# A change to a kernel

A Trainium2 kernel in raw Bass. Each change is traced through the code before it is run; then its result is given, and at the end why.

## The kernel

This version passes the check below. Parts that the changes do not touch are left out, as marked.

~~~python
from contextlib import ExitStack
import concourse.bass as bass
from concourse import mybir
F32 = mybir.dt.float32
BF16 = mybir.dt.bfloat16
F32R = mybir.dt.float32r
U32 = mybir.dt.uint32
ALU = mybir.AluOpType
ACT = mybir.ActivationFunctionType
AX = mybir.AxisListType
P = 128
NB = 16
CTX = 96
GB = 4
# ... lines 15 to 19 left out
NC0 = 10
G0 = E0 + 1
def wait(eng, sem, value):
    if isinstance(value, int) and value <= 0:
        return
    eng.wait_ge(sem, value)
# ... lines 26 to 30 left out
    def sem(self, name):
        self.phase_sems.append(self.nc.alloc_semaphore(name))
        return self.phase_sems[-1]
# ... lines 34 to 39 left out
class At:
    def __init__(self, n, par, pairs):
        self.n, self.par, self.pairs = n, par, pairs
    def __add__(self, k):
        return At(self.n + k, (self.par + k) % 2, self.pairs + (self.par + k) // 2)
    def __sub__(self, k):
        return self + -k
    def inside(self):
        return not isinstance(self.n, int) or 0 <= self.n < NB
def pipeline(eng, body):
    for n in range(-2, 2):
        body(At(n, n % 2, n // 2))
    with eng.Fori(1, NB // 2 - 1) as k:
        body(At(2 * k, 0, k))
        body(At(2 * k + 1, 1, k))
    for n in range(NB - 2, NB + 1):
        body(At(n, n % 2, n // 2))
def follows(g):
    return not isinstance(g, int) or g > 0
def loop_groups(eng, body):
    body(0)
# ... lines 61 to 67 stand in the diff
    nq = heads // 4
    hb = max(1, nt // 4)
    small = hd < 64
    scale = float(hd) ** -0.5
    sc, tr, ov = K.bank[2:4], K.bank[4:6], K.bank[6:8]
    if cross:
        order = {"v": 0, "x": 1, "k": 0, "q": 1, "o": 0}
    else:
        order = {"k": 0, "v": 1, "o": 0, "x": 1, "q": 0} if hb == 1 else {"k": 0, "v": 0, "o": 0, "x": 1, "q": 0}
    def bank_of(use, n=0):
        return K.bank[order[use] + n]
    with ExitStack() as ctx:
        def sb(n, shape, dt=F32):
            return ctx.enter_context(nc.sbuf_tensor(f"{name}_{n}", shape, dt))
        def sem(n):
            return K.sem(f"{name}_{n}")
        st, mv, ve, rs = sb("st", [P, 6]), sb("mv", [P, 2]), sb("ve", [P, 1]), sb("rs", [P, 1])
        carrier, carriers = sb("carrier", [P, 1]), sb("carriers", [P, 4, 2])
# ... lines 86 to 92 stand in the diff
        pT = sb("pT", [P, 2, 4, P])
        oT = sb("oT", [P, nt, P])
        negmax, total, rtotal = sb("negmax", [P, 4, 4]), sb("total", [P, 4, 4]), sb("rtotal", [P, 4, 4])
        stats, rooted = sem("stats"), sem("rooted")
# ... lines 97 to 103 stand in the diff
            sem(n) for n in ("p_turned", "attended", "o_kept", "projected", "added"))
        p_kept = [sem("p_kept0"), sem("p_kept1")]
        block = ctx.enter_context(nc.Block())
        def quad(b, j):
            return nq * b.n + j
        def slot(b, j):
            return j if nq == 4 else 2 * b.par + j
        def kept_p(b, j):
            return (nq // 2) * b.n + j // 2 + 1
        def last_use(eng, use, b):
            if cross:
                {"v": lambda: (wait(eng, added, b.n - 2), keys(eng, b)), "x": lambda: wait(eng, q_kept, b.n),
                 "k": lambda: wait(eng, v_kept, b.n), "q": lambda: None,
                 "o": lambda: (keys(eng, b + 3), wait(eng, v_kept, min_seq(b.n + 3)))}[use]()
            elif hb == 1:
                {"k": lambda: wait(eng, q_kept, min_seq(b.n + 1)), "v": lambda: wait(eng, x_turned, min_seq(b.n + 1)),
                 "o": lambda: keys(eng, b + 2), "x": lambda: wait(eng, v_kept, b.n),
                 "q": lambda: (wait(eng, added, b.n - 2), keys(eng, b - 1))}[use]()
            else:
                {"k": lambda: wait(eng, q_kept, 2 * min_seq(b.n + 1)), "v": lambda: keys(eng, b),
                 "o": lambda: wait(eng, v_kept, 2 * min_seq(b.n + 3)), "x": lambda: wait(eng, v_kept, 2 * b.n),
                 "q": lambda: (wait(eng, added, b.n - 2), wait(eng, v_kept, 2 * b.n - 1),
                               wait(eng, x_turned, b.n + 1))}[use]()
        def min_seq(n):
            return min(n, NB) if isinstance(n, int) else n
# ... lines 129 to 136 stand in the diff
                stats_x(b + 2)
                turn_p(b, 0)
                make_k(b + 1)
                spread_k(b + 1, 0)
                attend(b - 1, 3)
                score(b, 3)
                spread_k(b + 1, 1)
                norm_x(b + 2)
                turn_p(b, 1)
                make_v(b + 1)
                attend(b, 0)
                score(b + 1, 0)
                spread_k(b + 1, 2)
                turn_p(b, 2)
                project(b - 1)
                turn_x(b + 2)
                attend(b, 1)
                score(b + 1, 1)
                spread_k(b + 1, 3)
                turn_p(b, 3)
                make_q(b + 2)
                attend(b, 2)
            else:
                score(b + 1, 0)
                stats_x(b + 2)
                turn_p(b, 0)
                make_v(b + 1)
                norm_x(b + 2)
                attend(b - 1, 1)
                score(b + 1, 1)
                turn_x(b + 2)
                turn_p(b, 1)
                make_k(b + 2)
                make_q(b + 2)
                attend(b, 0)
                project(b - 1)
        def run(eng, **steps):
            def checked(step):
                return (lambda b, *j: b.inside() and step(b, *j)) if step else (lambda *_: None)
# ... lines 176 to 181 stand in the diff
            ops.tensor_tensor(kblk[:, b.par, heads4, :], kT[:, b.par, :].unsqueeze(1).to_broadcast([P, 4, P]),
                              K.headmask[:, heads4].unsqueeze(2).to_broadcast([P, 4, P]), ALU.mult).then_inc(k_spread[j % 2], 1)
        @block.tensor
        def _(pe):
            def turn_x(b):
                wait(pe, normed, b.n + 1)
                last_use(pe, "x", b)
                pe.transpose(bank_of("x")[:, 0:P], xn[:, :], K.ident[:, :]).then_inc(turned, 1)
            def make_q(b):
                wait(pe, x_turned, b.n + 1)
                last_use(pe, "q", b)
                for n in range(hb):
                    for t in range(4 * n, min(4 * n + 4, nt)):
                        mm = pe.matmul(bank_of("q", n)[:, (t % 4) * P:(t % 4 + 1) * P],
                                       wq[:, t * P:(t + 1) * P], xT[:, b.par, :], start=True, stop=True)
                    mm.then_inc(q_made, 1)
            def make_k(b):
                if cross:
                    wait(pe, ctx_loaded[b.par], 16 * (b.pairs + 1))
                else:
                    wait(pe, x_turned, b.n + 1)
                last_use(pe, "k", b)
                for n in range(hb):
                    for t in range(4 * n, min(4 * n + 4, nt)):
                        mm = pe.matmul(bank_of("k", n)[:, (t % 4) * P:(t % 4 + 1) * P],
                                       wk[:, t * P:(t + 1) * P], cb[:, b.par, :], start=True, stop=True)
                    mm.then_inc(k_made, 1)
            def make_v(b):
                width = min(512, nt * P)
                last_use(pe, "v", b)
                for n in range(hb):
                    pe.matmul(bank_of("v", n)[:, 0:width], cb[:, b.par, :],
                              wv[:, n * 512:n * 512 + width], start=True, stop=True).then_inc(v_made, 1)
            def score(b, j):
                s = sc[j % 2]
                wait(pe, q_kept, hb * (b.n + 1))
# ... lines 218 to 224 stand in the diff
                if small:
                    mm = pe.matmul(s[:, :], qT[:, b.par, 0, :], kblk[:, b.par, 4 * j:4 * j + 4, :],
# ... lines 227 to 234 stand in the diff
                wait(pe, p_kept[j % 2], kept_p(b, j) - 1)
                for h in range(4):
                    mm = pe.transpose(tr[j % 2][:, h * P:(h + 1) * P], p[:, slot(b, j), h, :], K.ident[:, :])
                mm.then_inc(p_turned, 1)
            def attend(b, j):
                wait(pe, p_kept[j % 2], kept_p(b, j))
                if j == 0:
                    wait(pe, v_kept, hb * (b.n + 1))
                    wait(pe, o_kept, hb * b.n)
                for h in range(4 * j, 4 * j + 4):
                    if small:
                        mm = pe.matmul(ov[0][:, 0:P], v[:, b.par, h * P:(h + 1) * P], pT[:, j % 2, h % 4, :],
                                       start=h == 0, stop=h == heads - 1)
                    else:
                        t, r = h // 2, h % 2
                        mm = pe.matmul(ov[t // 4][64 * r:64 * r + 64, (t % 4) * P:(t % 4 + 1) * P],
                                       v[:, b.par, h * 64:(h + 1) * 64], pT[:, j % 2, h % 4, :],
                                       start=True, stop=True)
                mm.then_inc(attended, 1)
            def project(b):
                wait(pe, o_kept, hb * (b.n + 1))
# ... lines 256 to 259 left out
                for t in range(nt):
                    mm = pe.matmul(o, oT[:, t, :], wo[:, t, :], start=t == 0, stop=bo is None and t == nt - 1)
                if bo is not None:
                    mm = pe.matmul(o, K.ones[0:1, :], bo[0:1, :], start=False, stop=True)
                mm.then_inc(projected, 1)
            for s, n in weights:
                pe.wait_ge(s, n)
            run(pe, make_k=make_k, make_v=make_v, make_q=make_q, turn_x=turn_x, project=project, score=score,
                turn_p=turn_p, attend=attend)
        @block.vector
        def _(dve):
            def stats_x(b):
                if isinstance(b.n, int) and b.n < NB - 2:
# ... lines 273 to 282 left out
            def norm_x(b):
                wait(dve, rooted, b.n + 1)
                wait(dve, turned, b.n)
                nc.vector.tensor_scalar(xn[:, :], K.x[:, seq(b.n), :].rearrange("p a d -> p (a d)"),
                                        mv[:, 0:1], rs[:, 0:1], ALU.subtract, ALU.mult).then_inc(normed, 1)
            def turn_x(b):
                wait(dve, turned, b.n + 1)
                nc.vector.tensor_copy(xT[:, b.par, :], bank_of("x")[:, 0:P]).then_inc(x_turned, 1)
            def make_q(b):
                for n in range(hb):
# ... lines 293 to 313 stand in the diff
            def make_v(b):
                wait(dve, attended, nq * (b.n - 1))
                for n in range(hb):
                    wait(dve, v_made, hb * b.n + n + 1)
                    src = bank_of("v", n)
                    if small:
                        dst = v[:, b.par, :].rearrange("p (h s) -> p h s", s=136)[:, :, 0:hd]
                        nc.vector.tensor_copy(dst, src[:, 0:P].rearrange("p (h d) -> p h d", h=heads)).then_inc(v_kept, 1)
                    else:
                        nc.vector.tensor_copy(v[:, b.par, n * 512:(n + 1) * 512], src[:, :]).then_inc(v_kept, 1)
# ... lines 324 to 326 left out
            def score(b, j):
                wait(dve, scored, quad(b, j) + 1)
                if masked_max:
# ... lines 330 to 345 left out
            def turn_p(b, j):
# ... lines 347 to 353 left out
            def project(b):
                wait(dve, projected, b.n + 1)
                xb = K.x[:, seq(b.n), :].rearrange("p a d -> p (a d)")
                nc.vector.tensor_tensor(xb, bank_of("o")[:, 0:P], xb, ALU.add).then_inc(added, 1)
            for s, n in weights:
                dve.wait_ge(s, n)
            run(dve, **({"spread_k": spread_k} if small else {}), stats_x=stats_x, norm_x=norm_x, turn_x=turn_x, make_q=make_q, make_k=make_k, make_v=make_v,
                score=score, turn_p=turn_p, project=project)
        @block.gpsimd
        def _(pool):
            def stats_x(b):
                wait(pool, stats, 3 * b.n + 3)
                nc.gpsimd.tensor_tensor(rs[:, :], ve[:, :], K.mhalf[:, 0:1], ALU.pow).then_inc(rooted, 1)
            def score(b, j):
                if not j and not (b - 1).inside():
                    return
                b, j = (b, j - 1) if j else (b - 1, nq - 1)
                divide(b, j)
# ... lines 372 to 377 stand in the diff
                nc.gpsimd.tensor_tensor(q, q, rtotal[:, slot(b, j), :].unsqueeze(2).to_broadcast([P, 4, P]),
                                        ALU.mult).then_inc(scaled, 1)
            def turn_p(b, j):
                if isinstance(b.n, int) and b.n == NB - 1 and j == nq - 2:
# ... lines 382 to 390 stand in the diff
                for to, source, loaded in later:
                    sp.dma_start(to, source).then_inc(loaded, 16)
        if cross:
            @block.sync
            def _(sp):
                def make_k(b):
                    wait(sp, v_made, b.n - 1)
                    sp.dma_start(cb[:, b.par, :], ctxT[:, seq(b.n), :].rearrange("p a d -> p (a d)")).then_inc(ctx_loaded[b.par], 16)
                run(sp, make_k=make_k)
        @block.scalar
        def _(act):
            def score(b, j):
                wait(act, maxed, quad(b, j) + 1)
                wait(act, p_turned, quad(b, j) - 3)
                for h in range(4):
                    at = p[:, slot(b, j), h, :]
                    source = at if masked_max else sc[j % 2][:, h * P:(h + 1) * P]
                    e = nc.scalar.activation(at, source, ACT.Exp, scale=-1.0 if masked_max else 1.0,
                                             bias=negmax[:, slot(b, j), h:h + 1],
                                             accum_out=total[:, slot(b, j), h:h + 1])
                e.then_inc(exped, 1)
# ... lines 412 to 420 stand in the diff
                    wait(act, attended, quad(b, j) - 1)
                    nc.scalar.activation(pT[:, 1, :, :].rearrange("p h q -> p (h q)"), tr[1][:, :],
                                         ACT.Copy).then_inc(p_kept[1], 1)
            def attend(b, j):
# ... lines 425 to 428 left out
                for n in range(hb):
                    w = min(4, nt)
                    dst = oT[:, 4 * n:4 * n + w, :].rearrange("p t d -> p (t d)")
                    if small:
                        nc.scalar.activation(dst, ov[n][:, 0:w * P], ACT.Identity, bias=bv[:, 0:1]).then_inc(o_kept, 1)
                    else:
# ... lines 435 to 441 stand in the diff
        n = tensors[0].shape[-1] // NG
        yield [t[:, g * n:(g + 1) * n] for t in tensors]
def normalise(K, name, xT=None, split=None, logits=None, wr=None, n=0, weights=(), weights_split=(),
              weights_high=(), thirds=None):
    nc = K.nc
    W = GB * P
    turned_ps, product_ps, logit_ps = K.bank[0:2], K.bank[2:4], K.bank[4:6]
    with ExitStack() as ctx:
        def sb(s, shape, dt=F32):
            return ctx.enter_context(nc.sbuf_tensor(f"{name}_{s}", shape, dt))
        def sem(s):
            return K.sem(f"{name}_{s}")
        st, mv = sb("st", [P, NB, 6]), sb("mv", [P, NB, 2])
        ve, rs, xn = sb("ve", [P, NB]), sb("rs", [P, NB]), sb("xn", [P, 2, GB, P])
# ... lines 456 to 465 left out
        def _(pe):
            for s, c in weights:
                pe.wait_ge(s, c)
            for g in range(NG + 2 if split else NG):
                if g < NG:
# ... lines 471 to 474 left out
                    for i in range(GB):
                        mm = pe.transpose(turned_ps[g % 2][:, i * P:(i + 1) * P], xn[:, g % 2, i, :], K.ident[:, :])
                    mm.then_inc(turned, 1)
# ... lines 478 to 483 left out
                if split and r >= 0:
                    pe.wait_ge(product_kept, r + 1)
                    wait(pe, saved, r - 1)
                    for i in range(GB):
                        mm = pe.transpose(logit_ps[r % 2][:, 32 * i:32 * i + n],
                                          product[:, r % 2, i * P:(i + 1) * P], K.ident[0:n, 0:n])
                    mm.then_inc(product_turned, 1)
        @block.vector
        def _(dve):
            for k, group in enumerate((range(GB), range(GB, NB))):
                cols = slice(group[0], group[-1] + 1)
                for b in group:
                    last = nc.vector.bn_stats(st[:, b, :], K.x[:, b, :])
                last.then_inc(stats, 1)
                dve.wait_ge(stats, 3 * k + 1)
                for b in group:
                    last = nc.vector.bn_aggr(mv[:, b, :], st[:, b, :])
                last.then_inc(stats, 1)
                dve.wait_ge(stats, 3 * k + 2)
                nc.vector.tensor_scalar(ve[:, cols], mv[:, cols, 1], EPS, None, ALU.add).then_inc(stats, 1)
            for g in range(NG + 3 if split else NG):
                if g < NG:
                    dve.wait_ge(rooted, 1 if g == 0 else 2)
                    wait(dve, turned, g - 1)
                    for i in range(GB):
                        b = GB * g + i
                        last = nc.vector.tensor_scalar(xn[:, g % 2, i, :], K.x[:, b, :], mv[:, b, 0:1],
                                                       rs[:, b:b + 1], ALU.subtract, ALU.mult)
                    last.then_inc(normed, 1)
# ... lines 513 to 524 left out
        def _(act):
            for s, c in weights:
                act.wait_ge(s, c)
            for g in range(NG):
                for w, high, _ in pieces(weights_split, g):
                    nc.scalar.activation(high, w, ACT.Copy).then_inc(high_made, 1)
# ... lines 531 to 537 left out
                nc.scalar.activation(to, turned_ps[g % 2][:, :], ACT.Copy).then_inc(kept, 1)
                if split:
                    nc.scalar.activation(split[0][:, g * W:(g + 1) * W], turned_ps[g % 2][:, :],
                                         ACT.Copy).then_inc(parted_high, 1)
        @block.gpsimd
        def _(pool):
# ... lines 544 to 549 left out
            for g in range(NG):
# ... lines 551 to 554 left out
                if split:
                    pool.wait_ge(parted_high, g + 1)
                    cols = slice(g * W, (g + 1) * W)
                    nc.gpsimd.tensor_tensor(split[1][:, cols], xg[:, g % 2, :], split[0][:, cols].bitcast(F32),
                                            ALU.subtract).then_inc(parted_low, 1)
# ... lines 560 to 572 left out
def part_matmul(pe, out, a, b, start=True, stop=True):
    pe.matmul(out, a[0], b[0], start=start, stop=False)
    pe.matmul(out, a[0], b[1], start=False, stop=False)
    return pe.matmul(out, a[1], b[0], start=False, stop=stop)
def route(K, name, logits, gates, experts, shared, gT, weights_split=(), casts=()):
    nc = K.nc
    E = experts
    with ExitStack() as ctx:
        def sb(s, shape, dt=F32):
            return ctx.enter_context(nc.sbuf_tensor(f"{name}_{s}", shape, dt))
        def sem(s):
            return K.sem(f"{name}_{s}")
        e, prob = sb("e", [P, NB, E]), sb("prob", [P, NB, E])
        z, mx, tot = sb("z", [P, NB]), sb("mx", [P, NB]), sb("tot", [P, NB])
        top, idx, idxf = sb("top", [P, NB, 8]), sb("idx", [P, NB, 8], U32), sb("idxf", [P, NB, 8])
# ... lines 588 to 598 left out
        def _(act):
# ... lines 600 to 603 left out
            else:
                nc.scalar.activation(e[:, :, :], logits[:, :, :], ACT.Exp, scale=-1.0).then_inc(exped, 1)
            for w, high, _ in weights_split:
                nc.scalar.activation(high, w, ACT.Copy).then_inc(weights_high, 1)
# ... lines 608 to 610 left out
        def _(dve):
# ... lines 612 to 616 left out
            if shared:
                link(nc.vector.tensor_reduce(mx[:, :], logits[:, :, 0:E], AX.X, ALU.max))
                nc.vector.tensor_tensor(e[:, :, :], logits[:, :, 0:E], over(mx[:, :]), ALU.subtract).then_inc(shifted, 1)
# ... lines 620 to 627 left out
            for b in range(NB):
                last = nc.vector.max(top[:, b, :], prob[:, b, :])
            link(last)
            for b in range(NB):
                last = nc.vector.max_index(idx[:, b, :], top[:, b, :], prob[:, b, :])
# ... lines 633 to 641 left out
            last = nc.vector.tensor_tensor(gates[:, :, 0:E], hot0[:, :, :], over(mx[:, :]), ALU.mult)
            if shared:
                link(nc.vector.tensor_scalar(z[:, :], z[:, :], 1.0, None, ALU.add))
                last = nc.vector.reciprocal(gates[:, :, E], z[:, :])
            last.then_inc(routed, 1)
# ... lines 647 to 661 left out
        def _(pe):
            pe.wait_ge(chain, CHAIN)
            for g in range(NG):
                wait(pe, kept, g - 1)
                for i in range(GB):
                    mm = pe.transpose(turned_ps[g % 2][:, i * P:(i + 1) * P], parts[:, GB * g + i, :], K.identb[:, :])
                mm.then_inc(turned, 1)
def shared_mixture(K, name, gT, w_gate, w_up, w_down, sel):
    nc = K.nc
    gate_ps, up_ps, spread_ps, down_ps, out_ps = K.bank[0:2], K.bank[2:4], K.bank[4:6], K.bank[6], K.bank[7]
    W = GB * P
    with ExitStack() as ctx:
        def sb(s, shape, dt=F32):
            return ctx.enter_context(nc.sbuf_tensor(f"{name}_{s}", shape, dt))
        def sem(s):
            return K.sem(f"{name}_{s}")
        silu, prod, hidden = sb("silu", [P, 2, W]), sb("prod", [P, 2, W]), sb("hidden", [P, 2, W])
        high, low = sb("high", [P, 2, W], F32R), sb("low", [P, 2, W], F32R)
# ... lines 680 to 685 left out
        def before(eng, sem, g, c, k):
            wait(eng, sem, NC0 * g + c - k + 1)
        @block.tensor
        def _(pe):
            def up(g, c):
# ... lines 691 to 693 left out
                part_matmul(pe, gate_ps[c % 2][:, :], [w[:, cols] for w in w_gate], xg).then_inc(gated, 1)
                before(pe, produced, g, c, 2)
                part_matmul(pe, up_ps[c % 2][:, :], [w[:, cols] for w in w_up], xg).then_inc(raised, 1)
# ... lines 697 to 699 left out
            def down(g, c):
# ... lines 701 to 703 left out
                part_matmul(pe, down_ps[:, :], [w[:, c, :] for w in w_down],
                            [high[:, c % 2, :], low[:, c % 2, :]], start=c == 0, stop=c == NC0 - 1).then_inc(multiplied, 1)
            def turn(g):
                wait(pe, y_kept, g + 1)
                for i in range(GB):
                    mm = pe.transpose(out_ps[:, i * P:(i + 1) * P], yT[:, i * P:(i + 1) * P], K.ident[:, :])
                mm.then_inc(y_turned, 1)
            def group(g):
# ... lines 712 to 724 left out
        def _(act):
            def keep_y(g):
                wait(act, multiplied, NC0 * (g + 1))
                nc.scalar.activation(yT[:, :], down_ps[:, :], ACT.Copy).then_inc(y_kept, 1)
            def group(g):
# ... lines 730 to 738 left out
        def _(dve):
# ... lines 740 to 743 left out
            def group(g):
                for c in range(NC0):
# ... lines 746 to 748 left out
                    nc.vector.tensor_tensor(prod[:, c % 2, :], silu[:, c % 2, :], up_ps[c % 2][:, :],
                                            ALU.mult).then_inc(produced, 1)
# ... lines 751 to 763 left out
        def _(pool):
            def group(g):
                for c in range(NC0):
                    before(pool, parted_high, g, c, 0)
                    before(pool, multiplied, g, c, 2)
                    nc.gpsimd.tensor_tensor(low[:, c % 2, :], hidden[:, c % 2, :], high[:, c % 2, :].bitcast(F32),
                                            ALU.subtract).then_inc(parted_low, 1)
            loop_groups(pool, group)
def mixture(K, name, gT, w1, b1, w2, b2, sel, out, stored):
    nc = K.nc
    W = GB * P
    NT = 32
    up_ps, spread_ps, down_ps, out_ps = K.bank[0:4], K.bank[4:6], K.bank[6], K.bank[7]
    with ExitStack() as ctx:
        def sb(s, shape, dt=F32):
            return ctx.enter_context(nc.sbuf_tensor(f"{name}_{s}", shape, dt))
        def sem(s):
            return K.sem(f"{name}_{s}")
        geluT, hidden = sb("geluT", [P, 4, W]), sb("hidden", [P, 4, W])
        high, low = sb("high", [P, 4, W], F32R), sb("low", [P, 4, W], F32R)
# ... lines 784 to 789 left out
        def before(eng, sem, g, c, k):
            wait(eng, sem, NT * g + c - k + 1)
        @block.tensor
        def _(pe):
            def up(g, c):
                e = c // 4
                before(pe, gelued, g, c, 4)
                part_matmul(pe, up_ps[c % 4][:, :], [w[:, c * P:(c + 1) * P] for w in w1],
                            [x[:, bass.ds(g * W, W)] for x in K.xsplit]).then_inc(raised, 1)
# ... lines 799 to 811 left out
            def turn(g):
                wait(pe, y_kept, g + 1)
                for i in range(GB):
                    mm = pe.transpose(out_ps[:, i * P:(i + 1) * P], yT[:, i * P:(i + 1) * P], K.ident[:, :])
                mm.then_inc(y_turned, 1)
            def group(g):
# ... lines 818 to 830 left out
        def _(act):
            def keep_y(g):
                wait(act, multiplied, NT * (g + 1))
                nc.scalar.activation(yT[:, :], down_ps[:, :], ACT.Copy).then_inc(y_kept, 1)
            def group(g):
# ... lines 836 to 845 left out
        def _(dve):
# ... lines 847 to 850 left out
            def weigh(g, c):
# ... lines 852 to 855 left out
                nc.vector.tensor_tensor(hidden[:, c % 4, :], geluT[:, c % 4, :], spread_ps[c // 4 % 2][:, :],
                                        ALU.mult).then_inc(weighed, 1)
            def part(g, c):
                before(dve, weighed, g, c, 0)
                before(dve, multiplied, g, c, 4)
                nc.vector.tensor_copy(high[:, c % 4, :], hidden[:, c % 4, :]).then_inc(parted_high, 1)
            def group(g):
# ... lines 863 to 870 left out
        def _(pool):
            def group(g):
                for c in range(NT):
                    before(pool, parted_high, g, c, 0)
                    before(pool, multiplied, g, c, 4)
                    nc.gpsimd.tensor_tensor(low[:, c % 4, :], hidden[:, c % 4, :], high[:, c % 4, :].bitcast(F32),
                                            ALU.subtract).then_inc(parted_low, 1)
# ... lines 878 to 885 left out
def standardised_attention(K, name, xT, wq, wk, wv, wo, weights=(), weights_low=()):
    nc = K.nc
    W = GB * P
# ... lines 889 to 891 left out
    with ExitStack() as ctx:
        def sb(s, shape, dt=F32):
            return ctx.enter_context(nc.sbuf_tensor(f"{name}_{s}", shape, dt))
        def sem(s):
            return K.sem(f"{name}_{s}")
        qT, kT, v = sb("qT", [P, W]), sb("kT", [P, W]), sb("v", [P, 2, W])
# ... lines 898 to 901 left out
        q_made, k_made, v_made, q_kept, k_kept, v_kept = (
            sem(s) for s in ("q_made", "k_made", "v_made", "q_kept", "k_kept", "v_kept"))
# ... lines 904 to 910 left out
        def part(t, i):
            return t[..., i * P:(i + 1) * P]
        def run(step, *parts):
            for g in range(-1, NG + 2):
                step(g, *((lambda n, f=f: f(n) if 0 <= n < NG else None) for f in parts))
        @block.tensor
        def _(pe):
            def project_in(g):
                cols = slice(g * W, (g + 1) * W)
                context = K.ctxT[:, GB * g:GB * (g + 1), :]
                wait(pe, q_kept, g)
                pe.matmul(q_ps[:, :], wq, xT[:, cols], start=True, stop=True).then_inc(q_made, 1)
                wait(pe, k_kept, g)
                pe.matmul(k_ps[:, :], wk, context.rearrange("p i t -> p (i t)"), start=True, stop=True).then_inc(k_made, 1)
            def project_v(g):
                context = K.ctxT[:, GB * g:GB * (g + 1), :]
                wait(pe, v_kept, g)
                for i in range(GB):
                    mm = pe.matmul(part(v_ps, i), context[:, i, :], wv, start=True, stop=True)
                mm.then_inc(v_made, 1)
            def score(g):
                pe.wait_ge(q_kept, g + 1)
                pe.wait_ge(k_kept, g + 1)
                wait(pe, exped, g - 1)
                for i in range(GB):
                    mm = pe.matmul(part(score_ps[g % 2], i), part(qT, i), part(kT, i), start=True, stop=True)
                mm.then_inc(scored, 1)
# ... lines 938 to 943 left out
            def turn_p(g):
                pe.wait_ge(scaled, g + 1)
                wait(pe, added, g)
                for i in range(GB):
                    mm = pe.transpose(part(turned_ps, i), part(p[:, g % 2, :], i), K.ident[:, :])
                mm.then_inc(turned, 1)
            def attend(g):
                pe.wait_ge(p_kept, g + 1)
                wait(pe, o_kept, g)
                for i in range(GB):
                    mm = pe.matmul(part(attended_ps, i), part(v[:, g % 2, :], i), part(pT, i), start=True, stop=True)
                mm.then_inc(attended, 1)
            def project(g):
                pe.wait_ge(o_kept, g + 1)
                for i in range(GB):
                    mm = pe.matmul(part(out_ps, i), part(oT, i), wo, start=True, stop=True)
                mm.then_inc(projected, 1)
# ... lines 961 to 973 left out
        def _(act):
# ... lines 975 to 982 left out
            def keep_in(g):
                act.wait_ge(q_made, g + 1)
                wait(act, scored, g)
                nc.scalar.activation(qT[:, :], q_ps[:, :], ACT.Copy).then_inc(q_kept, 1)
                act.wait_ge(k_made, g + 1)
                nc.scalar.activation(kT[:, :], k_ps[:, :], ACT.Copy).then_inc(k_kept, 1)
            def keep_p(g):
                act.wait_ge(turned, g + 1)
                wait(act, attended, g)
                nc.scalar.activation(pT[:, :], turned_ps[:, :], ACT.Copy).then_inc(p_kept, 1)
            def keep_o(g):
                act.wait_ge(attended, g + 1)
                wait(act, projected, g)
                nc.scalar.activation(oT[:, :], attended_ps[:, :], ACT.Copy).then_inc(o_kept, 1)
# ... lines 997 to 1003 left out
        def _(dve):
# ... lines 1005 to 1009 left out
            def keep_v(g):
                dve.wait_ge(v_made, g + 1)
                wait(dve, attended, g - 1)
                nc.vector.tensor_copy(v[:, g % 2, :], v_ps[:, :]).then_inc(v_kept, 1)
            def scale(g):
# ... lines 1015 to 1017 left out
                nc.vector.tensor_tensor(p4, p4, rtot[:, g % 2, :].unsqueeze(2).to_broadcast([P, GB, P]),
                                        ALU.mult).then_inc(scaled, 1)
            def average(g):
                dve.wait_ge(scored, g + 1)
                for i in range(GB):
                    last = nc.vector.bn_stats(st[:, i, :], part(score_ps[g % 2], i))
                link(last)
                for i in range(GB):
                    last = nc.vector.bn_aggr(mv[:, i, :], st[:, i, :])
# ... lines 1027 to 1041 left out
            def find_shift(g):
# ... lines 1043 to 1045 left out
                nc.vector.tensor_tensor(shift[:, g % 2, :], negmax[:, g % 2, :], rs[:, g % 2, :], ALU.mult).then_inc(shifted, 1)
# ... lines 1047 to 1053 left out
            run(step, average, scale, add, deviate, find_shift, keep_v)
        @block.gpsimd
        def _(pool):
            for g in range(NG):
                pool.wait_ge(varied, g + 1)
                nc.gpsimd.tensor_tensor(rs[:, g % 2, :], ve[:, g % 2, :], K.mhalf[:, 0:GB], ALU.pow).then_inc(rooted, 1)
                for w, high, low in pieces(weights_low, g):
                    nc.gpsimd.tensor_tensor(low, w, high.bitcast(F32), ALU.subtract)
def decoder(nc, A, out, phases=7):
    K = Shared(nc)
    with ExitStack() as ctx:
        def sb(n, shape, dt=F32):
            return ctx.enter_context(nc.sbuf_tensor(n, shape, dt))
        def sem(n):
            return ctx.enter_context(nc.semaphore(n))
        K.bank = [ctx.enter_context(nc.psum_tensor(f"bank{i}", [P, 512], F32)) for i in range(8)]
        K.x = sb("x_sb", [P, NB, P])
        K.ctxT = sb("ctxT_sb", [P, NB, P])
        K.ident, K.identb = sb("ident_sb", [P, P]), sb("identb", [P, P], BF16)
        K.mask, K.maskb = sb("mask_sb", [P, P]), sb("maskb", [P, 4, P], BF16)
# ... lines 1074 to 1080 stand in the diff
        sel0, sel1 = sb("sel0", [P, NC0 * P], BF16), sb("sel1", [P, E1 * P], BF16)
        b2, b2_rest = sb("b2", [P, 3 * P], BF16), sb("b2_rest", [P, P])
        K.x_loaded = [sem(f"x_loaded{g}") for g in range(NG)]
        consts_loaded = sem("consts_loaded")
        stored = sem("stored")
        w, loaded = {}, {}
        attn1 = ctx.enter_context(ExitStack())
        layer0 = ctx.enter_context(ExitStack())
        attn0 = ctx.enter_context(ExitStack())
        with nc.Block() as block:
            groups = {"self0": ["a_w", "a_b", "a_bo"], "cross0": ["c_wq", "c_wkv", "c_wo", "c_bo"],
                      "ffn0": ["f_wr", "f_wgu", "f_wd", "f_sel"], "self1": ["s_wqkv", "s_wo"],
                      "cross1": ["t_wqo", "t_wkv"], "ffn1": ["m_wr", "m_w1", "m_b1", "m_w2", "m_b2", "m_sel"]}
            for gname, scope in (("cross1", ctx), ("ffn1", ctx), ("self1", attn1), ("self0", layer0),
                                 ("cross0", layer0), ("ffn0", layer0)):
                loaded[gname] = (sem(f"loaded_{gname}"), 16 * len(groups[gname]))
# ... lines 1097 to 1103 stand in the diff
                for g in range(NG):
                    sp.dma_start(K.x[:, GB * g:GB * (g + 1), :],
                                 A["x"][GB * g:GB * (g + 1), :, :].rearrange("b t d -> t b d")).then_inc(K.x_loaded[g], 16)
            @block.scalar
            def _(act):
                for n, t in (("ident", K.ident), ("mask", K.mask), ("headmask", K.headmask), ("iota", K.iota)):
                    act.dma_start(t[:, :], A[n]).then_inc(consts_loaded, 16)
                for n in groups["self0"]:
                    act.dma_start(w[n][:, :], A[n]).then_inc(loaded["self0"][0], 16)
            @block.gpsimd
            def _(pool):
                nc.gpsimd.memset(v_small[:, :, :], 0.0)
# ... lines 1116 to 1122 left out
                nc.vector.tensor_copy(K.maskb[:, :, :], K.mask[:, :].unsqueeze(1).to_broadcast([P, 4, P]))
        later = [(w[n][:, :], A[n], loaded[g][0]) for g in ("cross0", "ffn0", "self1", "cross1", "ffn1") for n in groups[g]]
        later.append((K.ctxT[:, :, :], A["ctxT"], loaded["cross1"][0]))
        loaded["cross1"] = (loaded["cross1"][0], loaded["cross1"][1] + 16)
        a = w["a_w"]
# ... lines 1128 to 1148 stand in the diff
                route(K, "route0", logits0, gates0, E0, True, gT, casts=[(sel0[:, :], w["f_sel"][:, :])],
                      weights_split=[(w["f_wd"][:, :], d[0][:, :], d[1][:, :])])
                K.clear()
                shared_mixture(K, "ffn0", gT, [t[:, 0:NC0 * P] for t in gu], [t[:, NC0 * P:2 * NC0 * P] for t in gu],
                               [tiles(t, NC0) for t in d], sel0)
                K.clear()
        layer0.close()
        if phases > 3:
            s = w["s_wqkv"]
            attention(K, "self1", 16, 64, True, s[:, 0:1024], s[:, 1024:2048], s[:, 2048:3072],
                      tiles(w["s_wo"], 8), weights=[loaded["self1"]], kblk=kblk, masked_max=True)
            K.clear()
        attn1.close()
        if phases > 4:
            with ExitStack() as scope:
                def part(n, width):
                    return [scope.enter_context(nc.sbuf_tensor(f"{n}_{k}", [P, width], F32R)) for k in ("high", "low")]
                w1, w2 = part("m_w1", 4 * E1 * P), part("m_w2", 4 * E1 * P)
                with nc.sbuf_tensor("xT_sb", [P, NB * P], F32) as xT:
                    normalise(K, "norm_cross1", xT, weights=[loaded["ffn1"]],
                              weights_high=[(w["m_w1"][:, :], w1[0][:, :]), (w["m_w2"][:, :], w2[0][:, :])])
                    K.clear()
                    t, r = w["t_wqo"], w["t_wkv"]
                    standardised_attention(K, "cross1", xT, t[:, 0:P], r[:, 0:P], r[:, P:2 * P], t[:, P:2 * P],
                                           weights=[loaded["cross1"]],
                                           weights_low=[(w["m_w1"][:, :], w1[0][:, :], w1[1][:, :]),
# ... lines 1175 to 1180 stand in the diff
                    K.clear()
                    route(K, "route1", logits1, gates1, E1, False, gT, casts=[(sel1[:, :], w["m_sel"][:, :])])
                    K.clear()
                    mixture(K, "ffn1", gT, w1, w["m_b1"], [tiles(t, 32) for t in w2], b2, sel1, out, stored)
                    K.clear()
        if phases < 6:
            with nc.Block() as block:
                @block.sync
                def _(sp):
                    for gname, (q, n) in loaded.items():
# ... lines 1191 to 1193 left out
def layout(inputs):
    import numpy as np
    I = {k: np.asarray(v) for k, v in inputs.items()}
    def rows(a):
# ... lines 1198 to 1244 left out
~~~

## The check

Each version is built for the chip and then run in the instruction-level simulator with its race detector on. The run must end, and the outputs must be finite and agree with the reference within bounds. A version can fail by a data race, a semaphore race, a deadlock, NaN or inf, wrong values, a read of memory that it has not written, or a refusal by the build. The simulator fills memory that was never written with NaN and refuses most reads of bytes that still belong to an earlier tile.

## Change 1, to the kernel above

~~~diff
--- before.py
+++ after.py
@@ -61,7 +61,7 @@
     with eng.Fori(1, NG) as g:
         body(g)
 def attention(K, name, heads, hd, causal, wq, wk, wv, wo, bq=None, bk=None, bv=None, bo=None,
-              p_on_act=False, ctxT=None, weights=(), later=(), kblk=None, v=None, clean=None,
+              p_on_act=False, ctxT=None, weights=(), later=(), kblk=None, v=None, clean=(),
               masked_max=False):
     nc, cross = K.nc, ctxT is not None
     nt = heads * hd // P
@@ -86,7 +86,8 @@
         xn, xT = sb("xn", [P, P]), sb("xT", [P, 2, P])
         kT = sb("kT", [P, 2, P]) if small else None
         cb = sb("cb", [P, 2, P]) if cross else xT
-        qT = sb("qT", [P, 2, nt, P])
+        qT = sb("qT", [P, 2, nt, P]) if small else [sb(f"q_{k}", [P, 2, nt, P], F32R) for k in ("high", "low")]
+        k_whole = None if small else sb("k_whole", [P, nt, P])
         kblk = sb("kblk", [P, 2, heads, P]) if small else kblk
         v = v if small else sb("v", [P, 2, nt * P])
         p = sb("p", [P, 4, 4, P])
@@ -97,7 +98,8 @@
         normed, turned, x_turned = sem("normed"), sem("turned"), sem("x_turned")
         ctx_loaded = [sem("ctx_loaded0"), sem("ctx_loaded1")]
         q_made, k_made, v_made = sem("q_made"), sem("k_made"), sem("v_made")
-        q_kept, k_kept, k_kept2, v_kept = sem("q_kept"), sem("k_kept"), sem("k_kept2"), sem("v_kept")
+        q_kept, k_kept, v_kept = sem("q_kept"), sem("k_kept"), sem("v_kept")
+        q_high, k_high, k_low = sem("q_high"), sem("k_high"), sem("k_low")
         k_spread = [sem("k_spread0"), sem("k_spread1")]
         scored, maxed, exped, inverted, scaled = (sem(n) for n in ("scored", "maxed", "exped", "inverted", "scaled"))
         p_turned, attended, o_kept, projected, added = (
@@ -129,8 +131,6 @@
         def keys(eng, b):
             n = min_seq(b.n + 1)
             wait(eng, k_kept, hb * n)
-            if not small:
-                wait(eng, k_kept2, hb * n)
         def body(b, make_k, spread_k, make_v, make_q, turn_x, project, score, turn_p, attend, stats_x, norm_x):
             if nq == 4:
                 score(b, 2)
@@ -176,6 +176,10 @@
             names = ("make_k", "spread_k", "make_v", "make_q", "turn_x", "project", "score", "turn_p", "attend", "stats_x", "norm_x")
             assert set(steps) <= set(names)
             pipeline(eng, lambda b: body(b, **{n: checked(steps.get(n)) for n in names}))
+        def halves(b, n, r):
+            rows = slice(64 * r, 64 * r + 64)
+            return [k_whole[rows, 4 * n:4 * n + 4, :]] + [
+                k[rows, b.par, 8 * n:8 * n + 8, :].rearrange("p (t r) d -> p t r d", r=2)[:, :, r, :] for k in kblk]
         def spread_keys(eng, ops, b, j):
             wait(eng, k_kept, b.n + 1)
             heads4 = slice(4 * j, 4 * j + 4)
@@ -218,7 +222,7 @@
                 if small:
                     wait(pe, k_spread[j % 2], 2 * b.n + j // 2 + 1)
                 else:
-                    keys(pe, b)
+                    wait(pe, k_low, hb * b.n + (j // 2 if hb == 2 else 0) + 1)
                 wait(pe, maxed if masked_max else exped, quad(b, j) - 1)
                 if causal and not masked_max:
                     pe.matmul(s[:, :], K.identb[:, :], K.maskb[:, :], start=True, stop=False)
@@ -227,8 +231,8 @@
                                    start=not causal, stop=True)
                 else:
                     for t in range(2 * j, 2 * j + 2):
-                        mm = pe.matmul(s[:, (t % 2) * 256:(t % 2 + 1) * 256], qT[:, b.par, t, :],
-                                       kblk[:, b.par, 2 * t:2 * t + 2, :], start=True, stop=True)
+                        mm = part_matmul(pe, s[:, (t % 2) * 256:(t % 2 + 1) * 256], [q[:, b.par, t, :] for q in qT],
+                                         [k[:, b.par, 2 * t:2 * t + 2, :] for k in kblk])
                 mm.then_inc(scored, 1)
             def turn_p(b, j):
                 wait(pe, scaled, quad(b, j) + 1)
@@ -293,21 +297,27 @@
                     wait(dve, q_made, hb * b.n + n + 1)
                     w = min(4, nt)
                     src = bank_of("q", n)[:, 0:w * P]
-                    dst = qT[:, b.par, 4 * n:4 * n + w, :].rearrange("p t d -> p (t d)")
                     if small:
+                        dst = qT[:, b.par, :, :].rearrange("p t d -> p (t d)")
                         nc.vector.tensor_scalar(dst, src, bq[:, 0:1], scale, ALU.add, ALU.mult).then_inc(q_kept, 1)
                     else:
-                        nc.vector.tensor_scalar(dst, src, scale, None, ALU.mult).then_inc(q_kept, 1)
+                        high, low = (q[:, b.par, 4 * n:4 * n + w, :].rearrange("p t d -> p (t d)") for q in qT)
+                        wait(dve, q_high, hb * b.n + n + 1)
+                        nc.vector.scalar_tensor_tensor(out=low, in0=src, scalar=scale, in1=high.bitcast(F32),
+                                                       op0=ALU.mult, op1=ALU.subtract).then_inc(q_kept, 1)
             def make_k(b):
                 for n in range(hb):
-                    wait(dve, k_made, hb * b.n + n + 1)
-                    src = bank_of("k", n)
                     if small:
+                        wait(dve, k_made, hb * b.n + n + 1)
+                        src = bank_of("k", n)
                         wait(dve, k_spread[1], 2 * (b.n - 1))
                         nc.vector.tensor_scalar(kT[:, b.par, :], src[:, 0:P], bk[:, 0:1], None, ALU.add).then_inc(k_kept, 1)
                     else:
-                        dst = kblk[0:64, b.par, 8 * n:8 * n + 8, :].rearrange("p (t r) d -> p t r d", r=2)[:, :, 0, :]
-                        nc.vector.tensor_copy(dst, src[0:64, :].rearrange("p (t d) -> p t d", t=4)).then_inc(k_kept, 1)
+                        wait(dve, k_kept, hb * b.n + n + 1)
+                        for r in range(2):
+                            whole, high, _ = halves(b, n, r)
+                            last = nc.vector.tensor_copy(high, whole)
+                        last.then_inc(k_high, 1)
             def spread_k(b, j):
                 if j % 2 == 0:
                     spread_keys(dve, nc.vector, b, j)
@@ -372,6 +382,13 @@
             def spread_k(b, j):
                 if j % 2:
                     spread_keys(pool, nc.gpsimd, b, j)
+            def make_k(b):
+                for n in range(hb):
+                    wait(pool, k_high, hb * b.n + n + 1)
+                    for r in range(2):
+                        whole, high, low = halves(b, n, r)
+                        last = nc.gpsimd.tensor_tensor(low, whole, high.bitcast(F32), ALU.subtract)
+                    last.then_inc(k_low, 1)
             def divide(b, j):
                 wait(pool, inverted, quad(b, j) + 1)
                 q = p[:, slot(b, j), :, :]
@@ -382,9 +399,9 @@
                     divide(b, nq - 1)
             for s, n in weights:
                 pool.wait_ge(s, n)
-            run(pool, **({"spread_k": spread_k} if small else {}), stats_x=stats_x, score=score, turn_p=turn_p)
-            if clean is not None:
-                nc.gpsimd.memset(clean, 0.0)
+            run(pool, **({"spread_k": spread_k} if small else {"make_k": make_k}), stats_x=stats_x, score=score, turn_p=turn_p)
+            for t in clean:
+                nc.gpsimd.memset(t, 0.0)
         if later:
             @block.sync
             def _(sp):
@@ -412,9 +429,14 @@
             def make_k(b):
                 for n in range(hb):
                     wait(act, k_made, hb * b.n + n + 1)
-                    dst = kblk[64:128, b.par, 8 * n:8 * n + 8, :].rearrange("p (t r) d -> p t r d", r=2)[:, :, 1, :]
-                    nc.scalar.activation(dst, bank_of("k", n)[64:128, :].rearrange("p (t d) -> p t d", t=4),
-                                         ACT.Copy).then_inc(k_kept2, 1)
+                    wait(act, k_low, hb * b.n - hb + n + 1)
+                    nc.scalar.activation(k_whole[:, 4 * n:4 * n + 4, :].rearrange("p t d -> p (t d)"),
+                                         bank_of("k", n)[:, :], ACT.Copy).then_inc(k_kept, 1)
+            def make_q(b):
+                for n in range(hb):
+                    wait(act, q_made, hb * b.n + n + 1)
+                    nc.scalar.activation(qT[0][:, b.par, 4 * n:4 * n + 4, :].rearrange("p t d -> p (t d)"),
+                                         bank_of("q", n)[:, :], ACT.Copy, scale=scale).then_inc(q_high, 1)
             def turn_p(b, j):
                 if j % 2:
                     wait(act, p_turned, quad(b, j) + 1)
@@ -435,7 +457,7 @@
                         nc.scalar.activation(dst, ov[n][:, 0:w * P], ACT.Copy).then_inc(o_kept, 1)
             for s, n in weights:
                 act.wait_ge(s, n)
-            run(act, score=score, attend=attend, **({} if small else {"make_k": make_k}),
+            run(act, score=score, attend=attend, **({} if small else {"make_k": make_k, "make_q": make_q}),
                 **({"turn_p": turn_p} if p_on_act else {}))
 def pieces(weights_split, g):
     for tensors in weights_split:
@@ -1074,7 +1096,6 @@
         K.headmask, K.iota = sb("headmask_sb", [P, 16]), sb("iota_sb", [P, 16])
         K.ones, K.mean = sb("ones", [1, P]), sb("mean", [P, P])
         K.mhalf = sb("mhalf", [P, NB])
-        K.xsplit = [sb("x_high", [P, NB * P], F32R), sb("x_low", [P, NB * P], F32R)]
         logits0, gates0 = sb("logits0", [P, NB, G0]), sb("gates0", [P, NB, G0])
         logits1, gates1 = sb("logits1", [P, NB, E1]), sb("gates1", [P, NB, E1])
         gT = sb("gT", [P, NB * P], BF16)
@@ -1097,7 +1118,7 @@
                 for n in groups[gname]:
                     w[n] = scope.enter_context(nc.sbuf_tensor(f"{n}_sb", list(A[n].shape), F32))
                 if scope is attn1:
-                    kblk = scope.enter_context(nc.sbuf_tensor("kblk", [P, 2, 16, P], F32))
+                    kblk = [scope.enter_context(nc.sbuf_tensor(f"kblk_{k}", [P, 2, 16, P], F32R)) for k in ("high", "low")]
             v_small = attn0.enter_context(nc.sbuf_tensor("v_small", [P, 2, 16 * 136], F32))
             @block.sync
             def _(sp):
@@ -1128,21 +1149,21 @@
         tiles = lambda t, n: t[:, :].rearrange("p (t d) -> p t d", t=n)
         attention(K, "self0", 16, 8, True, a[:, 0:P], a[:, P:2 * P], a[:, 2 * P:3 * P],
                   tiles(a[:, 3 * P:4 * P], 1), w["a_b"][:, 0:1], w["a_b"][:, 1:2], w["a_b"][:, 2:3], w["a_bo"], p_on_act=True,
-                  weights=[loaded["self0"]], later=later, v=v_small, clean=kblk[:, :, :, :])
+                  weights=[loaded["self0"]], later=later, v=v_small, clean=[k[:, :, :, :].bitcast(F32) for k in kblk])
         K.clear()
         attn0.close()
         if phases > 1:
             c = w["c_wkv"]
             attention(K, "cross0", 8, 64, False, w["c_wq"], c[:, 0:512], c[:, 512:1024],
                       tiles(w["c_wo"], 4), bo=w["c_bo"], ctxT=A["ctxT"], weights=[loaded["cross0"]],
-                      kblk=kblk[:, :, 0:8, :])
+                      kblk=[k[:, :, 0:8, :] for k in kblk])
             K.clear()
         if phases > 2:
             u = w["f_wgu"]
             with ExitStack() as parts:
                 def part(n, width):
                     return [parts.enter_context(nc.sbuf_tensor(f"{n}_{k}", [P, width], F32R)) for k in ("high", "low")]
-                gu, d = part("f_wgu", 2 * NC0 * P), part("f_wd", NC0 * P)
+                gu, d, K.xsplit = part("f_wgu", 2 * NC0 * P), part("f_wd", NC0 * P), part("x0", NB * P)
                 normalise(K, "norm_ffn0", None, K.xsplit, logits0, w["f_wr"][:, :], G0, weights=[loaded["ffn0"]],
                           weights_split=[(u[:, :], gu[0][:, :], gu[1][:, :])])
                 K.clear()
@@ -1175,6 +1196,7 @@
                                                         (w["m_w2"][:, :], w2[0][:, :], w2[1][:, :])])
                     K.clear()
                 if phases > 5:
+                    K.xsplit = part("x1", NB * P)
                     third = lambda t: [t[:, k * P:(k + 1) * P] for k in range(3)]
                     normalise(K, "norm_ffn1", None, K.xsplit, logits1, w["m_wr"][:, :], E1, weights=[loaded["ffn1"]],
                               thirds=(w["m_b2"][:, :], b2_rest[:, :], third(b2)))
~~~

### Trace

1. Hunks in order.
- `clean` becomes a tuple of tensors.
- For hd 64, `qT` becomes two F32R buffers, and `k_whole` [P, nt, P] is new.
- `k_kept2` goes; `q_high`, `k_high` and `k_low` come.
- `keys` drops a wait.
- `halves` is new.
- `score` waits on `k_low` and issues three matmuls per t.
- DVE `make_q` and `make_k` are rewritten, and Pool gets `make_k`.
- The memset loops over `clean`.
- ACT `make_k` fills `k_whole`, and ACT `make_q` is new.
- The persistent `K.xsplit` goes.
- `kblk` becomes two F32R buffers in `attn1`.
- `K.xsplit` is now allocated inside the ffn0 and ffn1 scopes.

2. K chain. ACT waits `k_made`, then `k_low >= hb*b.n - hb + n + 1`, and writes `k_whole` with `k_kept`. DVE waits `k_kept`, writes high and increments `k_high`. Pool waits `k_high`, writes low and increments `k_low`. For hb = 2, b = 0, the ACT values are -1 and 0, both skipped; b = 5, n = 1 gives 10, which is K of item 4, half 1. Is `k_whole` overwritten early? No: that `k_low` follows both of its readers.

3. Score. With hb = 2, j = 3, b = 5 the wait is 10 + 1 + 1 = 12. The tiles are t = 6, 7, which lie in n = 1, whose increment is the 12th. With hb = 1 the wait is b + 1. High was written before `k_high`, so `k_low` covers it as well. The old parity readers, score(b-2), stand before `make_k(b)` on PE, and matmuls complete in program order, so `k_made` covers the overwrite.

4. Q chain. ACT waits `q_made`, reads the bank and increments `q_high`. DVE waits `q_high`, reads the same bank and writes low with `q_kept`. Can ACT and DVE collide on the bank? `wait(dve, q_high, hb * b.n + n + 1)` separates them. Bank reuse through `q_kept` follows both reads. For K only ACT now reads the bank, so dropping `k_kept2` from `keys` removes no reader.

5. Cycles in self1. In body(b), PE runs score(b,2), turn_p(b,0), make_k(b+1). ACT runs score(b,2), then make_k(b+1). DVE and Pool reach make_k(b+1) after their own score step. Turn_p(b,0) needs divide(b,0), done by Pool in the earlier body. PE make_k(b+1) needs `q_kept` 2(b+2), from make_q(b+1) at the end of body(b-1), where ACT make_q stands too. No back edge is found. In cross0, make_k(b+2) precedes make_q(b+2) on every engine, and project(b-1) waits `k_kept` for b+2, which is already queued on ACT. No cycle there either.

6. Operands. `scalar_tensor_tensor` has one PSUM input and one SBUF input. Pool reads SBUF only. Each `halves` operand of one instruction starts on the same partition, 0 or 64. The three score matmuls use F32R on both sides, and start=True on the second t comes after the first group is complete. Off-diagonal halves of both `kblk` buffers get zeros from `clean` in self0. cross0 and self1 both write head 2t+r on rows 64r, so the zeros survive.

7. Space, self0: `kblk` grows by 16,384 bytes and persistent `xsplit` shrinks by 16,384. The sum is level there.

8. Space, ffn0: `attn1` is still open, since `attn1.close()` comes after self1, and `xsplit` is back as `part("x0", NB * P)`. So this phase grows by 16,384. Add it up, per partition.
- Persistent: x and ctxT 16,384; ident, identb, mask, maskb 2,304; headmask, iota, mhalf 192; ones, mean 1,024; gT 4,096; sel0, sel1 4,608; b2, b2_rest 1,280. That makes 29,888. Logits and gates add roughly 1,700, E0 being unseen: about 31,500.
- cross1 and ffn1 weights: t_wqo, t_wkv 2,048; m_w1, m_w2 32,768 (E1 = 8 from `tiles(t, 32)`); m_sel 4,096; m_b2 512; small ones about 160. About 39,580.
- attn1: s_wqkv 12,288, s_wo 4,096, two `kblk` at 2*16*128*4 = 16,384 each. 49,152.
- layer0: a_w 2,048, c_wq 2,048, c_wkv 4,096, c_wo 2,048, f_wgu 10,240, f_wd 5,120, f_sel 5,120, two biases 1,024. 31,744.
- The subtotal is about 152,000.

9. ffn0 parts: gu 2*10,240 = 20,480; d 2*5,120 = 10,240; x0 2*8,192 = 16,384. That is 47,104, giving about 199,100. `shared_mixture` then takes silu, prod, hidden, high and low, each 2*512*4 = 4,096, so 20,480 more: about 219,600, before `yT` (another 2,048 if F32; its allocation is not printed) and the omitted lines.

10. The limit. The Trainium skill's SBUF page gives 224 KiB active less 16 KiB of descriptor scratch, about 208 KiB usable: 212,992 bytes. The total is above it by about 6,600 bytes on the five printed buffers alone. Does the old version fit by the same sum? It has 16,384 less: about 203,300, or 205,300 with `yT`, below 212,992. So the count agrees with a passing kernel. Does an unseen shape alter this? The big weights are fixed by the slices and splits that use them, and the small unknowns amount to a few hundred bytes.

11. Other phases. cross0 adds about 4 KiB for `qT`, 2 KiB for `k_whole` and 16 KiB for `kblk` but loses the 16 KiB of `xsplit`; its total stays near 185,000. self1 has layer0 closed and fits. In ffn1, `attn1` is closed and `xsplit` merely moved.

12. Weighing. The semaphore chains close, the riskiest being the `k_whole` reuse, closed by the `k_low` wait on ACT. The space shortage in ffn0 is independent of schedule and met during the build, when `shared_mixture` allocates. The one doubt is whether the allocator reserves the scratch: against the full 229,376 bytes the total would fit. The forecast is a refusal for lack of SBUF.

Verdict before the run: the build refuses it (chance of passing: 21 in 100).

### Result

The version was refused by the build.

~~~text
AssertionError: ran out of SBUF while allocating tensor norm_ffn0_product (dt.float32[17, 2, 512]); need 4096B, have 3200B (base=226144, top=229344)
  line 1264, in kernel: decoder(nc, aps, out)
  line 1167, in decoder: normalise(K, "norm_ffn0", None, K.xsplit, logits0, w["f_wr"][:, :], G0, weights=[loaded["ffn0"]],
  line 479, in normalise: product = sb("product", [n, 2, W]) if split else None
  line 473, in sb: return ctx.enter_context(nc.sbuf_tensor(f"{name}_{s}", shape, dt))
~~~

## Trying a fix

Steps 8 to 10 found the ffn0 space shortage; it surfaces earlier than shared_mixture, at norm_ffn0_product: base=226144 leaves 3200 of 4096 bytes. Both idle kblk buffers, 32,768 bytes, remain allocated beside x0. They should live, and be zeroed, only around cross0 and self1.

~~~diff
--- before.py
+++ after.py
@@ -1118,6 +1118,4 @@
                 for n in groups[gname]:
                     w[n] = scope.enter_context(nc.sbuf_tensor(f"{n}_sb", list(A[n].shape), F32))
-                if scope is attn1:
-                    kblk = [scope.enter_context(nc.sbuf_tensor(f"kblk_{k}", [P, 2, 16, P], F32R)) for k in ("high", "low")]
             v_small = attn0.enter_context(nc.sbuf_tensor("v_small", [P, 2, 16 * 136], F32))
             @block.sync
@@ -1148,15 +1146,24 @@
         a = w["a_w"]
         tiles = lambda t, n: t[:, :].rearrange("p (t d) -> p t d", t=n)
+        def zeroed_keys(scope, name, heads):
+            keys = [scope.enter_context(nc.sbuf_tensor(f"{name}_kblk_{k}", [P, 2, heads, P], F32R)) for k in ("high", "low")]
+            with nc.Block() as block:
+                @block.gpsimd
+                def _(pool):
+                    for t in keys:
+                        nc.gpsimd.memset(t[:, :, :, :].bitcast(F32), 0.0)
+            return keys
         attention(K, "self0", 16, 8, True, a[:, 0:P], a[:, P:2 * P], a[:, 2 * P:3 * P],
                   tiles(a[:, 3 * P:4 * P], 1), w["a_b"][:, 0:1], w["a_b"][:, 1:2], w["a_b"][:, 2:3], w["a_bo"], p_on_act=True,
-                  weights=[loaded["self0"]], later=later, v=v_small, clean=[k[:, :, :, :].bitcast(F32) for k in kblk])
+                  weights=[loaded["self0"]], later=later, v=v_small)
         K.clear()
         attn0.close()
         if phases > 1:
             c = w["c_wkv"]
-            attention(K, "cross0", 8, 64, False, w["c_wq"], c[:, 0:512], c[:, 512:1024],
-                      tiles(w["c_wo"], 4), bo=w["c_bo"], ctxT=A["ctxT"], weights=[loaded["cross0"]],
-                      kblk=[k[:, :, 0:8, :] for k in kblk])
-            K.clear()
+            with ExitStack() as scope:
+                attention(K, "cross0", 8, 64, False, w["c_wq"], c[:, 0:512], c[:, 512:1024],
+                          tiles(w["c_wo"], 4), bo=w["c_bo"], ctxT=A["ctxT"], weights=[loaded["cross0"]],
+                          kblk=zeroed_keys(scope, "cross0", 8))
+                K.clear()
         if phases > 2:
             u = w["f_wgu"]
@@ -1178,5 +1185,5 @@
             s = w["s_wqkv"]
             attention(K, "self1", 16, 64, True, s[:, 0:1024], s[:, 1024:2048], s[:, 2048:3072],
-                      tiles(w["s_wo"], 8), weights=[loaded["self1"]], kblk=kblk, masked_max=True)
+                      tiles(w["s_wo"], 8), weights=[loaded["self1"]], kblk=zeroed_keys(attn1, "self1", 16), masked_max=True)
             K.clear()
         attn1.close()
~~~

In ffn0 both key buffers are gone, so it needs 16,384 bytes less than the passing kernel. self1 gets its 32,768 bytes after layer0 closes, and cross0 needs only 16,384. Each memset sits in a block before the attention, as the v_small memset already does. The remaining risks are that block boundary under the race detector, the F32 zeros in F32R buffers, and a fault in the new chains that the build refusal hid. Chance of passing: 77 in 100.

The patched version failed with a data race.

~~~text
RaceCondition: Serialization hazard (Pool instruction with Q7 core 4 reading SBUF partitions 64-79 then Pool instruction with Q7 core 0 reading SBUF partitions 64-79): the earlier instruction is Pool instruction #125 and engine Pool is only synchronized with Pool instructions through #124 when the current instruction issues; two Q7 cores both reading, or both writing, the same 16 SBUF partitions at the same time can corrupt data and hang the Pool engine (seen on trn2 hardware). Make the Pool engine wait for the earlier instruction's completion before it issues the current one.
Earlier instruction:
I-2241 :  PL TensorTensor wait:S[cross0_inverted]>=1 out=[dt.float32@cross0_p_set:[[2048, 128], [1, 512]]] in=[dt.float32@cross0_p_set:[[2048, 128], [1, 512]], dt.float32@cross0_rtotal_set:[[16, 128], [1, 4], [0, 128]]] op=AluOpType.mult  update:S[cross0_scaled]++1
Current instruction:
[cut]
~~~

### A second try, on top of the first

The space fault is gone: the build finished, and the race it hid now shows. Pool instruction #125, the cross0 multiply that updates cross0_scaled, covers 128 partitions, so core 4 reads 64-79. The current instruction is cut; it is likely Pool make_k with r = 1, whose operands from halves start at partition 64, so core 0 reads 64-79. No wait orders it after #125. The change's Pool make_k set this off. Waits would be needed before r = 1 subtracts and, in self1, after them too, with counts that follow the schedule. DVE has no such core split, so the subtract moves there, with a wait on k_high before it reads high. No other printed Pool operand starts past partition 0.

~~~diff
--- before.py
+++ after.py
@@ -319,4 +319,9 @@
                             last = nc.vector.tensor_copy(high, whole)
                         last.then_inc(k_high, 1)
+                        wait(dve, k_high, hb * b.n + n + 1)
+                        for r in range(2):
+                            whole, high, low = halves(b, n, r)
+                            last = nc.vector.tensor_tensor(low, whole, high.bitcast(F32), ALU.subtract)
+                        last.then_inc(k_low, 1)
             def spread_k(b, j):
                 if j % 2 == 0:
@@ -383,11 +388,4 @@
                 if j % 2:
                     spread_keys(pool, nc.gpsimd, b, j)
-            def make_k(b):
-                for n in range(hb):
-                    wait(pool, k_high, hb * b.n + n + 1)
-                    for r in range(2):
-                        whole, high, low = halves(b, n, r)
-                        last = nc.gpsimd.tensor_tensor(low, whole, high.bitcast(F32), ALU.subtract)
-                    last.then_inc(k_low, 1)
             def divide(b, j):
                 wait(pool, inverted, quad(b, j) + 1)
@@ -400,5 +398,5 @@
             for s, n in weights:
                 pool.wait_ge(s, n)
-            run(pool, **({"spread_k": spread_k} if small else {"make_k": make_k}), stats_x=stats_x, score=score, turn_p=turn_p)
+            run(pool, **({"spread_k": spread_k} if small else {}), stats_x=stats_x, score=score, turn_p=turn_p)
             for t in clean:
                 nc.gpsimd.memset(t, 0.0)
~~~

Every printed Pool operand now starts at partition 0, so each core keeps its own partitions. DVE increments k_low after both reads of k_whole, so the waits of ACT and PE keep their counts and meaning. The new wait on k_high concerns only earlier DVE work, so it closes no cycle. Both SBUF inputs of each subtract start in one quadrant. What remains is a race or wrong value in the later phases, which no run has reached yet. Chance of passing: 80 in 100.

The patched version passed the check.

The run confirms both moves together: `kblk` lives only around cross0 and self1, and DVE does the subtract. The first move was run alone: it ended the refusal, and the version then failed with the race. The second was not run without the first. The patched version was not run on a chip. The patch cures both faults. It gives up Pool's share of the change and adds two zeroing blocks. `clean` and its memset loop, which no call now uses, could go.

## Why change 1 failed

What the phase adds up to decides the build. Moving `K.xsplit` into the `parts` scope saves nothing in ffn0, since `part("x0", NB * P)` takes the same 16,384 bytes back, while `attn1` holds one more buffer of that size. Before the change it held one, and the phase fitted. The 16,384 bytes of descriptor scratch are the Trainium skill's figure.

The second fault is one of order inside Pool. By the Trainium skill's GPSIMD page, a Q7 core starts its share of the next Pool instruction while other cores may still be in the one before. The cores are counted from the operand's start partition, so operands that start at 0 and at 64 give the same partitions to different cores. Before the change every printed Pool operand started at partition 0, which kept each core on its own partitions.

On a chip. The build refuses this version, so no program exists and nothing reaches a chip.

The trace in hindsight. The forecast was right. Steps 8 to 10 decided it. Step 8 is false in "Logits and gates add roughly 1,700": the 17 in the build's message is G0, so they take 2*1,088 + 2*512 = 3,200. Step 10 is false in "the small unknowns amount to a few hundred bytes", being 1,500 low from that item alone. Step 12 is false in "when `shared_mixture` allocates": `product` in `norm_ffn0` fails earlier, a phase that steps 8 to 11 did not total. Step 9's `yT` and step 8's value of E0 rested on unprinted lines. The result bears on step 12's doubt: likely the scratch is counted in the base, since the printed tensors, with `xg` taken as 4,096, fall about 16 KiB short of it.

The first try's run showed a fault that the refusal had hidden. Step 12's "The semaphore chains close" is false for order within Pool: step 6 noted start partitions 0 and 64, but not that this changes which Q7 core serves a partition.

To carry over. When a change doubles a buffer held across phases, or moves another into a narrower scope, total every phase in which the held buffer is open, including the locals of each call in that phase and the 16 KiB scratch. When it gives Pool an operand whose start partition differs from that of other Pool operands on the same partitions, check its order against the Pool instructions before and after it.
